# A change to a kernel

A Trainium2 kernel in raw Bass. Each change is traced through the code before it is run; then its result is given, and at the end why.

## The inputs

From the reference program:

~~~python
kernel_name = 'mk_decoder_postln_d2_seqx_r2_0e640f'
~~~

The reference program's inputs, by name, type and shape:

~~~text
x: float32 [8, 100, 512]
ctx_1024: float32 [8, 722, 512]
L0_attn_Wq: float32 [512, 512]
L0_attn_bq: float32 [512]
L0_attn_Wk: float32 [512, 512]
L0_attn_bk: float32 [512]
L0_attn_Wv: float32 [512, 512]
L0_attn_bv: float32 [512]
L0_attn_Wo: float32 [512, 512]
L0_attn_bo: float32 [512]
L0_xattn_WQ: float32 [512, 512]
L0_xattn_WK: float32 [512, 512]
L0_xattn_WV: float32 [512, 512]
L0_ffn_gate_w: float32 [512, 8]
L0_ffn_gate_b: float32 [8]
L0_ffn_w1: float32 [8, 512, 512]
L0_ffn_b1: float32 [8, 512]
L0_ffn_w2: float32 [8, 512, 512]
L0_ffn_b2: float32 [8, 512]
L0_ffn_w3: float32 [8, 512, 512]
L0_ffn_b3: float32 [8, 512]
L1_attn_Wq: float32 [512, 512]
L1_attn_Wk: float32 [512, 512]
L1_attn_Wv: float32 [512, 512]
L1_attn_Wo: float32 [512, 512]
L1_attn_W_down_kv: float32 [512, 128]
L1_attn_W_up_k: float32 [128, 512]
L1_attn_W_up_v: float32 [128, 512]
L1_xattn_Wq: float32 [1024, 512]
L1_xattn_bq: float32 [1024]
L1_xattn_Wk: float32 [1024, 512]
L1_xattn_bk: float32 [1024]
L1_xattn_Wv: float32 [1024, 512]
L1_xattn_bv: float32 [1024]
L1_xattn_Wo: float32 [512, 1024]
L1_xattn_bo: float32 [512]
L1_ffn_kernel: bfloat16 [512, 512]
L1_ffn_input_scale: float32 [1]
L1_ffn_kernel_scale: float32 [1]
L1_ffn_bias: bfloat16 [512]
~~~

## The kernel

This version passes the check below. Parts that the changes do not touch are left out, as marked.

~~~python
from contextlib import ExitStack
import numpy as np
import concourse.bass as bass
from concourse import mybir
ALU = mybir.AluOpType
ACT = mybir.ActivationFunctionType
AX = mybir.AxisListType
F32 = mybir.dt.float32
FR = mybir.dt.float32r
BF16 = mybir.dt.bfloat16
I32 = mybir.dt.int32
U32 = mybir.dt.uint32
P = 128
B, T, D = 8, 100, 512
S = 722
NH, HD = 16, 32
C = D // P
# ... lines 18 to 64 left out
    earlier = (np.arange(T)[:, None] < np.arange(T)[None, :]).astype(f)
# ... lines 66 to 83 left out
def program(nc, g, out):
    ctx = ExitStack()
    with ctx:
        def sb(name, shape, dt=F32, where=ctx):
            return where.enter_context(nc.sbuf_tensor(name, shape, dt))
# ... lines 89 to 93 left out
        def sem(name):
            held.append(nc.alloc_semaphore(name=name))
            return held[-1]
# ... lines 97 to 100 left out
        ps = ctx.enter_context(nc.psum_tensor("ps", [P, 8, 512], F32))
# ... lines 102 to 116 left out
        def product_stage(name, jobs, banks=8, first=0, ready=None, sync=None, vector=None, pool=None):
            filled, hi_done, lo_done = sem(name + "_filled"), sem(name + "_hi"), sem(name + "_lo")
            ready = ready or {}
            with nc.Block() as block:
# ... lines 121 to 132 left out
                def _(act):
                    for n, (emit, view, dst, bias, scale) in enumerate(jobs):
# ... lines 135 to 137 left out
                        nc.scalar.activation(to, src, ACT.Identity, bias=0.0 if bias is None else bias,
                                             scale=scale).then_inc(hi_done, 1)
# ... lines 140 to 203 left out
        def landed_first(landed, job):
            emit = job[0]
            def late(pe, view):
# ... lines 207 to 209 left out
        def fold_stage(name, chunks, a_rows, b_rows, dst, b_pair=None, extras=(), extra_jobs=()):
# ... lines 211 to 219 left out
            with nc.Block() as block:
# ... lines 221 to 265 left out
                def _(pe):
                    for k in range(chunks):
# ... lines 268 to 275 left out
                        for n, (column, rows_, lhs, rhs) in enumerate(extras):
                            mm = nc.tensor.matmul(ps[0:rows_, C, column:column + 1], lhs(k, ra[:, s, :], rb[:, s, :]),
                                                  rhs(k), start=(k == 0 and n == 0), stop=(k == chunks - 1),
                                                  skip_group_check=True)
# ... lines 280 to 295 left out
        def norm_stage(name, emit, residual, gain=None, turned=True, z=None, plain=None, sync=None,
                       scalar=None, vector=None, side=()):
            made, added, stat, aggr = (sem(f"{name}_{s}") for s in ("made", "added", "stat", "aggr"))
# ... lines 299 to 418 left out
        ph = ExitStack()
# ... lines 420 to 433 left out
        nothing = sb("nothing", [P, XW], F32, wst)
# ... lines 435 to 464 left out
        def add_bias(rows_landed, done, plus=None):
# ... lines 466 to 480 left out
        def front_stage():
# ... lines 482 to 486 left out
            made, biased, swapped, t1s, t2s, added, masked, widened = (sem("rope_" + n) for n in (
# ... lines 488 to 491 left out
            bank = lambda u: ps[:, 4 + at[u] % 4, :]
# ... lines 493 to 689 left out
        def first_attention_stage(q, k, v, phase, rows_landed, plus):
# ... lines 691 to 699 left out
            red, peaks, entered, ex, pv, summed, rc, spread, shared, yn, y_hi, y_lo, residual = (sem(f"att0_{s}") for s in (
                "max", "peaks", "entered", "exp", "values", "sums", "reciprocal", "spread", "shared", "y", "y_hi", "y_lo", "residual"))
            v_made, v_kept, made, added, stat, aggr, rooted, normed, flipped, hi_done, lo_done, folded, fold_hi, fold_lo = (
# ... lines 703 to 713 left out
            with nc.Block() as block:
# ... lines 715 to 720 left out
                def _(pe):
                    def scores(b):
# ... lines 723 to 734 left out
                        for c in range(C):
                            for r in range(HPC):
                                lanes = slice(r * HD, (r + 1) * HD)
                                mm = nc.tensor.matmul(ps[0:T, r, c * T:(c + 1) * T], q[lanes, c, b * T:(b + 1) * T],
                                                      k[lanes, c, b * T:(b + 1) * T], start=False, stop=True,
                                                      skip_group_check=True)
                                if c == C - 1:
                                    mm.then_inc(sc[r], 1)
                    def turned_scores(b, rs):
# ... lines 744 to 751 left out
                        for c in range(C):
                            for r in rs:
                                lanes = slice(r * HD, (r + 1) * HD)
                                mm = nc.tensor.matmul(turned_bank(r)[:, c * T:(c + 1) * T], k[lanes, c, b * T:(b + 1) * T],
                                                      q[lanes, c, b * T:(b + 1) * T], start=False, stop=True,
                                                      skip_group_check=True)
# ... lines 758 to 765 left out
                    def values(b):
# ... lines 767 to 776 left out
                        for c in range(C):
                            for r in range(HPC):
                                mm = nc.tensor.matmul(ps[r * HD:(r + 1) * HD, 6, C * T:(C + 1) * T], picks[0:T, c, :],
                                                      aT[:, b % 2, r, c, :], start=c == 0, stop=c == C - 1,
                                                      skip_group_check=True)
# ... lines 782 to 1029 left out
        def context_rows(name, qT, aT_out, scale, phase):
# ... lines 1031 to 1044 left out
            stored = [sem(f"{name}_stored{i}") for i in range(2)]
# ... lines 1046 to 1069 left out
            with nc.Block() as block:
# ... lines 1071 to 1156 left out
                def _(act):
                    def keep(b, js):
                        for j in js if b < B else ():
# ... lines 1160 to 1162 left out
                            if b >= 2 and j == 0:
                                act.wait_ge(scored, b - 1)
                                act.wait_ge(stored[b % 2], 16 * (b // 2))
# ... lines 1166 to 1170 left out
                    def split(b, pieces):
                        if b < B:
                            for i, rows_, j0, j1 in (PIECES[n] for n in pieces):
                                if i == 0:
                                    act.wait_ge(landed[b % RAWS], 32 * (b // RAWS + 1))
                                    if b >= 2:
                                        act.wait_ge(used, b - 1)
# ... lines 1178 to 1186 left out
                    def keep_p(b):
                        if b >= 2:
                            act.wait_ge(used, b - 1)
# ... lines 1190 to 1224 left out
                def _(dve):
                    def keep(b, js):
                        for j in js if b < B else ():
# ... lines 1228 to 1230 left out
                            if b >= 2 and j == BY_DVE[0]:
                                dve.wait_ge(scored, b - 1)
                                dve.wait_ge(stored[b % 2], 16 * (b // 2))
                            nc.vector.tensor_copy(ct[b % 2][:, :, j * P:j * P + keys(j)], tile_of(b, j)
                                                  ).then_inc(by_dve, 1)
                    def peaks(b):
# ... lines 1237 to 1239 left out
                        nc.vector.tensor_scalar(st[:, b % 2, 1:2], st[:, b % 2, 0:1], -scale, None,
                                                ALU.mult).then_inc(less, 1)
                    def share(b):
# ... lines 1243 to 1245 left out
                        nc.vector.tensor_scalar(pn[:, b % 2, :], pn[:, b % 2, :], st[:, b % 2, 3:4], None,
                                                ALU.mult).then_inc(even, 1)
                    def low_of_p(b):
                        if b >= 2:
                            dve.wait_ge(used, b - 1)
# ... lines 1251 to 1255 left out
                    def keep_natural(b):
                        dve.wait_ge(used, b + 1)
# ... lines 1258 to 1283 left out
        def context_columns(name, qT, aT_out, scale, phase, sums_out, qbk, rows_landed, beside):
            raw = raws
            ct = turned_ahead
            pk = sb(name + "_pk", [P, 2, KT, T], F32, phase)
            pT = sb(name + "_pT", [P, 2, KT, T], F32, phase)
            one = sb(name + "_one", [P, HD], F32, phase)
# ... lines 1290 to 1298 stand in the diff
                    for b in range(2, B):
                        if b >= RAWS:
                            sp.wait_ge(used, b - RAWS + 1)
                        load_context(sp, 1, b)
                        sp.wait_ge(scored, 2 * (b - 1))
                        load_turned(sp, b)
                @block.tensor
                def _(pe):
                    def scores(b):
# ... lines 1308 to 1310 left out
                        for i, rows_, j0, j1 in PARTS:
                            for j in range(j0, j1):
                                for k in range(C):
                                    mm = nc.tensor.matmul(ps[0:rows_, SB + i, (j - j0) * T:(j - j0 + 1) * T],
                                                          ct[b % 2][:, k, j * P:j * P + rows_], qT[:, k, b * T:(b + 1) * T],
                                                          start=k == 0, stop=k == C - 1, skip_group_check=True)
                            mm.then_inc(scored, 1)
                    def value(b, c):
                        if c == 0:
                            pe.wait_ge(even, b + 1)
                            pe.wait_ge(landed[b % RAWS], 32 * (b // RAWS + 1))
                            if b >= 1:
                                pe.wait_ge(a_kept, b)
                        for j in range(KT):
                            mm = nc.tensor.matmul(ps[:, VB, c * T:(c + 1) * T],
                                                  raw[b % RAWS][0:keys(j), j, c * P:(c + 1) * P],
                                                  pT[0:keys(j), b % 2, j, :], start=j == 0, stop=j == KT - 1,
                                                  skip_group_check=True)
                        if c == C - 1:
                            mm.then_inc(used, 1)
                            if b >= 1:
                                pe.wait_ge(counted, b)
                            for j in range(KT):
                                group = j % HPC
                                mm = nc.tensor.matmul(ps[group * HD:(group + 1) * HD, 5, 0:T], one[0:keys(j), :],
# ... lines 1336 to 1341 stand in the diff
                            scores(b + 1)
                        for c in range(C):
                            value(b, c)
                @block.scalar
                def _(act):
                    def expo(b):
                        act.wait_ge(less, b + 1)
                        for j in range(KT):
                            ins = nc.scalar.activation(pk[:, b % 2, j, :], pk[:, b % 2, j, :], ACT.Exp,
                                                       bias=st[:, b % 2, 1, j:j + 1], scale=scale)
                        ins.then_inc(ex, 1)
                    def keep_a(b):
                        act.wait_ge(used, b + 1)
                        nc.scalar.activation(aT_out[:, :, b * T:(b + 1) * T],
                                             ps[:, VB, 0:C * T].rearrange("p (c t) -> p c t", c=C),
                                             ACT.Identity).then_inc(a_kept, 1)
                    expo(0)
                    for b in range(B):
                        if b + 1 < B:
                            expo(b + 1)
                        keep_a(b)
# ... lines 1363 to 1368 stand in the diff
                        for i, rows_, j0, j1 in PARTS:
                            dve.wait_ge(scored, 2 * b + i + 1)
                            if b >= 2 and i == 0:
                                dve.wait_ge(even, b - 1)
                            nc.vector.tensor_tensor(
# ... lines 1374 to 1376 left out
                                ALU.add).then_inc(shifted, 1)
# ... lines 1378 to 1380 left out
                        nc.vector.tensor_scalar(st[:, b % 2, 1, :], st[:, b % 2, 0, :], -scale, None,
                                                ALU.mult).then_inc(less, 1)
                    def share(b):
# ... lines 1384 to 1386 left out
                        nc.vector.tensor_reduce(st[:, b % 2, 0, :], pk[:, b % 2], AX.X, ALU.add).then_inc(sums, 1)
# ... lines 1388 to 1390 left out
                        nc.vector.tensor_tensor(pT[:, b % 2], pk[:, b % 2],
                                                st[:, b % 2, 2, :].unsqueeze(2).to_broadcast([P, KT, T]),
                                                ALU.mult).then_inc(even, 1)
                    def count(b):
                        dve.wait_ge(summed, b + 1)
# ... lines 1396 to 1402 stand in the diff
                        if b + 1 < B:
                            shift(b + 1)
# ... lines 1405 to 1410 stand in the diff
        context_rows("ctx0", qT, a0, float(D) ** -0.5, st2)
        st2.close()
        qks.close()
        free_semaphores()
        late = ExitStack()
        n1, m1 = (sb_at("x1_" + n, [P, C, D], wv_at + 4 * C * D * i) for i, n in enumerate(("n1", "m1")))
        bvo = sb("x1_bvo", [P, D], F32, late)
        aux, uz, bb = sb("x1_aux", [P, C], F32, late), sb("x1_u", [P, C], F32, late), sb("x1_bb", [P, 1], F32, late)
        decay = sb("decay", [T, T], F32, late)
# ... lines 1420 to 1434 left out
        ph = ExitStack()
        indT = sb("indT", [E, N], FR, ph)
        chosen_at = nc.sbuf_base
        sb("chosen_fence", [P, N + 2 * D], F32, ph)
# ... lines 1439 to 1448 left out
        w_landed = [sem(f"ffn_landed{s}") for s in range(SLOTS)]
# ... lines 1450 to 1461 left out
        rows3 = sb_at("x1_rows", [3 * HD, D], shelf_at)
# ... lines 1463 to 1477 left out
        scattered = sem("rows_scattered")
# ... lines 1479 to 1507 left out
        chain, mm_s, lg_s = sem("gate_chain"), sem("gate_mm"), sem("gate_act")
# ... lines 1509 to 1522 left out
        folded, fold_kept = sem("folded"), sem("fold_kept")
# ... lines 1524 to 1542 left out
        with nc.Block() as block:
            CH = {}
            @block.vector
            def _(dve):
                done = [0]
# ... lines 1548 to 1603 left out
                step(nc.vector.tensor_tensor(square, by(tables["before"], E), across(tiles_of), ALU.mult))
# ... lines 1605 to 1638 left out
            def _(pe):
# ... lines 1640 to 1646 left out
                def fold_one(n):
                    kind, m = FOLD[n]
                    bank, cut = fold_bank(n), slice(m * P, (m + 1) * P)
                    if n >= 3:
                        pe.wait_ge(fold_kept, n - 2)
# ... lines 1652 to 1666 left out
                    elif kind == "rows":
                        pe.wait_ge(in_wq1, 16)
                        pe.wait_ge(in_wk1, 32)
                        pe.wait_ge(fold_kept, HC)
                        for k in range(HC):
                            for i, (key, rhs) in enumerate((("L1_xattn_bq", wk1[k // C][:, k % C, :]),
                                                            ("L1_xattn_bk", wq1[:, k, :]), ("L1_xattn_bv", woT[:, k, :]))):
                                mm = nc.tensor.matmul(bank[i * HD:(i + 1) * HD, :], col(key, k).to_broadcast([P, HD]), rhs,
                                                      start=k == 0, stop=k == HC - 1, skip_group_check=True)
                    elif kind == "cols":
                        pe.wait_ge(fold_kept, fold_at["rows", 0] + 1)
                        for i in range(2):
                            for c in range(C):
                                nc.tensor.matmul(bank[:, i * C + c:i * C + c + 1], rows3[:, c * P:(c + 1) * P],
                                                 ident[0:3 * HD, i * HD:i * HD + 1], start=True, stop=True,
                                                 skip_group_check=True)
                        for k in range(HC):
                            mm = nc.tensor.matmul(bank[:, 2 * C:2 * C + 1], col("L1_xattn_bq", k).to_broadcast([P, P]),
                                                  col("L1_xattn_bk", k), start=k == 0, stop=k == HC - 1, skip_group_check=True)
                    else:
                        mm = nc.tensor.matmul(bank, ident[0:3 * HD, 2 * HD:2 * HD + 1].to_broadcast([3 * HD, P]), rows3[:, :],
# ... lines 1688 to 1696 left out
                nc.tensor.matmul(ps[0:T, 3, 0:B * E], early[:, :], indh[:, :, :].rearrange("t b e -> t (b e)"),
                                 start=True, stop=False, skip_group_check=True)
                for b in range(B - 1):
                    n = B - 1 - b
                    mm = nc.tensor.matmul(ps[0:T, 3, (b + 1) * E:B * E].rearrange("t (b e) -> t b e", e=E),
                                          ones[:, 0:T], indh[:, b:b + 1, :].to_broadcast([T, n, E]),
                                          start=False, stop=b == B - 2, skip_group_check=True)
# ... lines 1704 to 1712 left out
            def _(act):
# ... lines 1714 to 1719 left out
                for n, (kind, m) in enumerate(FOLD):
                    act.wait_ge(folded, n + 1)
                    bank = fold_bank(n)
                    if kind == "rows":
                        to, src = rows3[:, :], bank[0:3 * HD, :]
                    elif kind == "cols":
                        nc.scalar.activation(aux[:], bank[:, 0:C], ACT.Identity)
# ... lines 1727 to 1733 stand in the diff
                    nc.scalar.activation(to, src, ACT.Identity).then_inc(fold_kept, 1)
                    if n == fold_at["rows", 0]:
                        act.wait_ge(in_wq1, 16)
                        act.wait_ge(in_wk1, 32)
                        for to, src, _low in SPLITS:
                            nc.scalar.activation(to, src, ACT.Identity).then_inc(split_hi, 1)
            @block.sync
            def _(sp):
# ... lines 1742 to 1745 left out
                sp.wait_ge(folded, fold_at["bvo", 0] + 1)
# ... lines 1747 to 1765 left out
        turned, kept, made, h1_kept, h2_kept, gated, gate_col, gate_rows, rows_kept, weighed, counted, v_flip, v_hi, v_lo, by_tile, tile_kept = (
            sem("ffn_" + s) for s in ("turned", "kept", "made", "h1_kept", "h2_kept", "gated", "gate_col", "gate_rows",
                                      "rows_kept", "weighed", "counted", "v_flip", "v_hi", "v_lo", "by_tile", "tile_kept"))
        summed, prep_hi, prep_lo = sem("kv_sum"), sem("prep_hi"), sem("prep_lo")
        sum_turned, sum_kept = sem("kv_sum_turned"), sem("kv_sum_kept")
# ... lines 1771 to 1776 left out
        def unit_made(eng, i, l):
            eng.wait_ge(made, unit_at[i, l] + 1)
# ... lines 1779 to 1781 left out
        with nc.Block() as block:
            @block.sync
            def _(sp):
# ... lines 1785 to 1790 left out
                for n in range(NL, len(units)):
                    expert = expert_of(sp, units[n][0])
                    if n >= SLOTS:
                        sp.wait_ge(made, n - SLOTS + 1)
# ... lines 1795 to 1804 left out
            def _(pe):
# ... lines 1806 to 1821 left out
                def turn_sum(c):
                    if c == 0:
                        pe.wait_ge(summed, 1)
                    else:
                        pe.wait_ge(sum_kept, c)
                    for k in range(C):
                        mm = nc.tensor.transpose(ps[:, 5, k * P:(k + 1) * P], rk[:, k, c * P:(c + 1) * P], ident[:, :])
                    mm.then_inc(sum_turned, 1)
                def fold_down(m):
                    if m == 0:
                        pe.wait_ge(sum_kept, C)
                    emit_products(nc.tensor, ps[:, 5, m * LAT:(m + 1) * LAT], [(sT[:, k, m * P:(m + 1) * P], rd[:, k, :])
                                                                               for k in range(C)])
                def layer(n):
# ... lines 1836 to 1841 left out
                    for m in range(C):
                        for k in range(C):
                            if l and m == 0:
                                pe.wait_ge((h1_kept, h2_kept)[l - 1], C * i + k + 1)
                            mm = nc.tensor.matmul(acc(n)[:, m, :], w[:, n % SLOTS, k, m * P:(m + 1) * P],
                                                  into[l][:, i % 2, k, :], start=k == 0, stop=k == C - 1,
                                                  skip_group_check=True)
                    mm.then_inc(made, 1)
# ... lines 1850 to 1866 left out
                pe.wait_ge(counted, C * MT)
# ... lines 1868 to 1872 left out
            def _(act):
# ... lines 1874 to 1879 left out
                def first_layer(n, i):
                    act.wait_ge(made, n + 1)
# ... lines 1882 to 1886 left out
                def total(i):
                    for m in range(C):
                        act.wait_ge(weighed, C * i + m + 1)
                        nc.scalar.activation(y[:, i % 2, m, :], y[:, i % 2, m, :], ACT.Relu,
                                             accum_out=vT[:, m, i:i + 1]).then_inc(counted, 1)
                keep(0)
                for n, (i, l) in enumerate(units):
# ... lines 1894 to 1903 left out
                    elif l == 1:
# ... lines 1905 to 1908 left out
                        if n in SUM_AT:
                            c = SUM_AT[n]
                            act.wait_ge(gated, UNDER_SUM)
                            act.wait_ge(sum_turned, c + 1)
                            nc.scalar.activation(sT[:, c, :], ps[:, 5, :], ACT.Identity).then_inc(sum_kept, 1)
# ... lines 1914 to 1923 left out
            def _(dve):
                def second_layer(n, i):
                    dve.wait_ge(made, n + 1)
                    if i >= 2:
                        unit_made(dve, i - 2, NL - 1)
                    for m in range(C):
                        nc.vector.tensor_scalar(h2[:, i % 2, m, :], acc(n)[:, m, :], bsel[:, m, i, 1:2], 0.0,
                                                ALU.add, ALU.max).then_inc(h2_kept, 1)
                def gate_of(i):
# ... lines 1933 to 1935 left out
                    nc.vector.tensor_reduce(gate[:, i % 2, :], gates[:, i % 2, :], AX.X, ALU.add).then_inc(gate_col, 1)
                def weigh(n, i):
                    dve.wait_ge(rows_kept, i + 1)
                    if i >= 2:
                        dve.wait_ge(counted, C * (i - 1))
                    dve.wait_ge(made, n + 1)
                    for m in range(C):
                        nc.vector.scalar_tensor_tensor(y[:, i % 2, m, :], acc(n)[:, m, :], bsel[:, m, i, 2:3], gate_row[:, i % 2, :],
                                                       ALU.add, ALU.mult).then_inc(weighed, 1)
                for n, (i, l) in enumerate(units):
# ... lines 1946 to 1951 left out
                    if n == PREP_AT:
                        dve.wait_ge(in_kv, 32)
                        nc.vector.tensor_tensor(rk[:], rk[:], rv[:], ALU.add).then_inc(summed, 1)
# ... lines 1955 to 1963 left out
            def _(pool):
                for i in range(MT):
# ... lines 1966 to 1968 left out
                    nc.gpsimd.tensor_tensor(gates[:, i % 2, :], rows_of_tile(i)[:, D:XW], mine[:, i, :],
                                            ALU.mult).then_inc(gated, 1)
        ff.close()
        picks, spreads = sb_at("picks1", [P, C, HD], picks_at), sb_at("spreads1", [P, C, P], picks_at + 4 * C * HD)
        assert 4 * C * (HD + P) <= 4 * 2 * C * P
# ... lines 1974 to 1980 left out
        ph.close()
        PIECE = C * D // B
        F8_LIMIT = -464.0
        k_tmp = [sb(f"k_quant{i}", [P, PIECE], F32, late) for i in range(2)]
        kq = sb("kernel", [P, C * D], BF16, late)
# ... lines 1986 to 1991 stand in the diff
        ph = ExitStack()
        qf_at = nc.sbuf_base
        qf, kf = sb("l1_q", [P, C, N], F32, ph), sb("l1_k", [P, C, N], F32, ph)
        v = sb("l1_v", [T, B, NH, VW], F32, ph)
        st1 = ExitStack()
# ... lines 1997 to 2003 left out
        high_m1, low_m1 = sem("m1_high"), sem("m1_low")
        def second_norm_stage():
            made, added, stat, aggr, rooted, normed, flipped, hi_done, lo_done, job_made, by_act, by_dve, wd_hi, wd_lo = (sem(f"norm2_{s}") for s in (
                "made", "added", "stat", "aggr", "rooted", "normed", "flipped", "hi", "lo", "job_made", "by_act", "by_dve",
# ... lines 2008 to 2015 left out
            JOB_BANKS = 3
# ... lines 2017 to 2020 left out
            def job_view(u):
                bank = ps[:, 5 + at[u] % JOB_BANKS, :]
                if u[0] == "v":
                    return bank[0:T, :]
                return bank[:, 0:HALF]
            with nc.Block() as block:
                block.sync(attention_loads)
                @block.tensor
                def _(pe):
                    def row(b):
                        if b >= 3:
                            pe.wait_ge(added, b - 2)
                        emit_products(nc.tensor, row_bank(b), [(chosen_tile[:, b * T:(b + 1) * T], Vn.hi[:, :]),
                                                               (chosen_tile[:, b * T:(b + 1) * T], Vn.lo[:, :])]).then_inc(made, 1)
# ... lines 2035 to 2098 left out
                def _(act):
                    def keep(u):
# ... lines 2101 to 2107 left out
                        nc.scalar.activation(to, job_view(u), ACT.Identity,
                                             scale=scale1 if u[0] == "q" else 1.0).then_inc(by_act, 1)
                    def norm(b):
                        act.wait_ge(rooted, 3 * b + 3)
                        nc.scalar.activation(x[0:T, b, :], x[0:T, b, :], ACT.Identity, bias=centre[:, b:b + 1],
                                             scale=rstd[0:T, b:b + 1]).then_inc(normed, 1)
# ... lines 2114 to 2197 left out
        def second_attention_stage(q, k, v, yT, phase, share_at):
# ... lines 2199 to 2206 left out
            made, added, stat, aggr, rooted, normed, flipped, hi_done, lo_done, q_made, q_kept = (sem(f"norm3_{s}") for s in (
# ... lines 2208 to 2218 left out
            bank = lambda key: ps[:, 4 + at[key] % 2, 0:C * T]
# ... lines 2220 to 2227 left out
            with nc.Block() as block:
# ... lines 2229 to 2236 left out
                def _(pe):
                    def scores(b):
                        for c in range(C):
                            for r in range(HPC):
# ... lines 2241 to 2243 left out
                                mm = nc.tensor.matmul(ps[0:T, r, c * T:(c + 1) * T], q[lanes, c, b * T:(b + 1) * T],
                                                      k[lanes, c, b * T:(b + 1) * T], start=True, stop=True,
                                                      skip_group_check=True)
# ... lines 2247 to 2255 left out
                    def values(b):
# ... lines 2257 to 2265 left out
                        for c in range(C):
                            for r in range(HPC):
                                mm = nc.tensor.matmul(ps[r * HD:(r + 1) * HD, 6, C * T:(C + 1) * T], picks[0:T, c, :],
                                                      aT[:, b % 2, r, c, :], start=c == 0, stop=c == C - 1,
                                                      skip_group_check=True)
# ... lines 2271 to 2348 left out
                def _(dve):
# ... lines 2350 to 2384 left out
                    def prepare():
# ... lines 2386 to 2388 left out
                        nc.vector.tensor_tensor(sc_in[:, 2:3], sc_in[:, 0:1], sc_k[:, 0:1], ALU.mult).then_inc(ones, 1)
# ... lines 2390 to 2483 left out
                def _(pool):
                    def fade(b, r):
                        pool.wait_ge(clip, unit(b, r))
                        e = E_[:, b % 2, r, :, :]
                        nc.gpsimd.tensor_tensor(e, e, decay[:, :].unsqueeze(1).to_broadcast([T, C, T]),
                                                ALU.mult).then_inc(faded, 1)
# ... lines 2490 to 2494 left out
                    def root(b):
                        pool.wait_ge(aggr, b + 1)
                        nc.gpsimd.tensor_scalar(rstd[0:T, b:b + 1], mv[0:T, b, 1:2], EPS, None, ALU.add).then_inc(rooted, 1)
# ... lines 2498 to 2509 left out
        second_attention_stage(qf, kf, v, yT, att, third + 4 * C * D)
        assert nc.sbuf_base <= picks_at
        att.close()
        ph.close()
# ... lines 2514 to 2519 stand in the diff
            v_, m_ = k_tmp[0][:], k_tmp[1][:]
            piece = kq[:, b * PIECE:(b + 1) * PIECE]
            steps = [lambda: nc.vector.tensor_scalar(v_, piece, sc_k[:, 1:2], None, ALU.mult)]
            steps += float8_steps(piece, v_, m_)
            for n, emit in enumerate(steps):
# ... lines 2525 to 2530 stand in the diff
        x16, xq, y16 = (sb(n, [T, B, D], BF16, ph) for n in ("x16", "xq", "y16"))
        xv, xm = (sb(n, [T, B, D], F32, ph) for n in ("x_scaled", "x_quant"))
        xqT = sb("xqT", [P, C, N], BF16, ph)
        over, bad = sb("f8_over", [T, B, 2], F32, ph), sb("f8_bad", [T, B, 2], F32, ph)
# ... lines 2535 to 2545 stand in the diff
            def _(pe):
                def context_out(b, ks):
                    if b >= B:
                        return
                    if b >= 3 and ks[0] == 0:
# ... lines 2551 to 2560 stand in the diff
                        pe.wait_ge(copied, b - 1)
                    bank = ps[:, 3 + b % 2, :].bitcast(BF16)
                    for c in range(C):
                        mm = nc.tensor.transpose(bank[:, c * T:(c + 1) * T], xq[:, b, c * P:(c + 1) * P], identB[0:T, 0:T])
                    mm.then_inc(turned, 1)
                def gemm(b):
                    pe.wait_ge(copied, b + 1)
                    if b >= 2:
# ... lines 2569 to 2574 stand in the diff
                    if b >= B - 2:
                        keep_array_busy(14 if b == B - 2 else 3)
                    turn(b)
                    if b >= B - 2:
                        keep_array_busy(3)
                    context_out(b + 3, (0,))
                    gemm(b)
                    context_out(b + 3, (1, 2, 3))
            @block.vector
# ... lines 2584 to 2589 stand in the diff
                    dve.wait_ge(stat, b + 1)
                    nc.vector.bn_aggr(mv[0:T, b, :], stats[0:T, b, :]).then_inc(aggr, 1)
                    dve.wait_ge(aggr, b + 1)
                    nc.vector.tensor_scalar(rstd[0:T, b:b + 1], mv[0:T, b, 1:2], EPS, None, ALU.add).then_inc(guarded, 1)
                def quantise(b):
# ... lines 2595 to 2599 left out
                    nc.vector.tensor_scalar(m_, m_, 2.0 ** -6, 1.5 * 2.0 ** 20, ALU.max, ALU.mult).then_inc(step_s, 1)
                    dve.wait_ge(step_s, 3 * b + 2)
                    dve.wait_ge(beyond, b + 1)
                    nc.vector.tensor_tensor(v_, v_, m_, ALU.add).then_inc(step_s, 1)
                    if b == LASTB:
# ... lines 2605 to 2607 left out
                def add_f8_bias(b):
                    dve.wait_ge(scaled, b + 1)
                    nc.vector.tensor_tensor(y16[:, b, :], y16[:, b, :], bias16[0:T, :], ALU.add).then_inc(biased, 1)
                    if b == LASTB:
                        dve.wait_ge(biased, b + 1)
                        dve.wait_ge(wide, b)
                        dve.wait_ge(normed, b + 1)
                        nc.vector.tensor_tensor(y32[:, b, :], x[0:T, b, :], y16[:, b, :], ALU.add).then_inc(wide, 1)
                def last_sums(b):
                    dve.wait_ge(wide, b + 1)
                    nc.vector.bn_stats(stats[0:T, b, :], y32[:, b, :]).then_inc(last_stat, 1)
                    dve.wait_ge(last_stat, b + 1)
                    nc.vector.bn_aggr(mv[0:T, b, :], stats[0:T, b, :]).then_inc(last_aggr, 1)
                    dve.wait_ge(last_aggr, b + 1)
                    nc.vector.tensor_scalar(rstd[0:T, b:b + 1], mv[0:T, b, 1:2], EPS, None, ALU.add).then_inc(last_guarded, 1)
                def last_norm(b):
# ... lines 2624 to 2629 stand in the diff
                    if b < B:
                        quantise(b)
                    if b + 2 < B:
                        add_rows(b + 2)
                    if 1 <= b <= B:
# ... lines 2635 to 2640 left out
            def _(pool):
# ... lines 2642 to 2645 left out
                def centred_root(b):
                    root(b, guarded, rooted)
                    pool.wait_ge(rooted, 2 * b + 1)
                    nc.gpsimd.tensor_scalar(centre[:, b:b + 1], mv[0:T, b, 0:1], rstd[0:T, b:b + 1], -1.0,
                                            ALU.mult, ALU.mult).then_inc(rooted, 1)
                def refuse(b):
                    pool.wait_ge(beyond, b + 1)
                    nc.gpsimd.tensor_scalar(bad[:, b, 0:1], over[:, b, 0:1], over[:, b, 1:2], 0.0, ALU.add, ALU.is_gt
                                            ).then_inc(refused, 1)
                    pool.wait_ge(refused, 2 * b + 1)
                    nc.gpsimd.tensor_scalar(bad[:, b, 1:2], bad[:, b, 0:1], 3e38, 3e38, ALU.mult, ALU.mult).then_inc(refused, 1)
                def take(b):
                    pool.wait_ge(step_s, 3 * (b + 1))
                    nc.gpsimd.tensor_tensor(xq[:, b, :], xv[:, b, :], xm[:, b, :], ALU.subtract).then_inc(taken, 1)
                def widen(b):
# ... lines 2661 to 2666 stand in the diff
                    if 0 < b and b + 1 < B:
                        centred_root(b + 1)
                    if b < B:
                        if b != LASTB:
                            take(b)
                        refuse(b)
                    if 1 <= b <= B and b - 1 != LASTB:
                        widen(b - 1)
                    if b >= 2:
                        root(b - 2, last_guarded, last_root)
            @block.scalar
            def _(act):
                def scale_in(b):
                    act.wait_ge(rooted, 2 * (b + 1))
                    nc.scalar.activation(x16[:, b, :], x[0:T, b, :], ACT.Identity, bias=centre[:, b:b + 1],
                                         scale=rstd[0:T, b:b + 1]).then_inc(rounded, 1)
                    act.wait_ge(rounded, b + 1)
                    nc.scalar.activation(xv[:, b, :], x16[:, b, :], ACT.Identity, scale=sc_in[0:T, 1:2]).then_inc(scaled_in, 1)
                def norm(b):
                    nc.scalar.activation(x[0:T, b, :], x[0:T, b, :], ACT.Identity, bias=centre[:, b:b + 1],
                                         scale=rstd[0:T, b:b + 1]).then_inc(normed, 1)
                def reach(b):
                    act.wait_ge(scaled_in, b + 1)
                    for i, (sign, left) in enumerate(((1.0, x16[:, b, :]), (-1.0, y16[:, b, :]))):
                        ins = nc.scalar.activation(left, xv[:, b, :], ACT.Relu, bias=limit[0:T, 0:1], scale=sign,
                                                   accum_out=over[:, b, i:i + 1])
                    ins.then_inc(beyond, 1)
# ... lines 2694 to 2697 left out
                def scale_out(b):
                    act.wait_ge(product, b + 1)
                    act.wait_ge(refused, 2 * (b + 1))
                    nc.scalar.activation(y16[:, b, :], ps[0:T, 5 + b % 2, :], ACT.Identity, bias=bad[:, b, 1:2],
                                         scale=sc_in[0:T, 2:3]).then_inc(scaled, 1)
# ... lines 2703 to 2713 left out
            def _(sp):
                for b in range(B):
                    sp.wait_ge(done, b + 1)
                    sp.dma_start(out[b], x[0:T, b, :]).then_inc(stored, 16)
                sp.wait_ge(stored, 16 * B)
# ... lines 2719 to 2734 left out
~~~

## The check

Each version is built for the chip and then run in the instruction-level simulator with its race detector on. The run must end, and the outputs must be finite and agree with the reference within bounds. A version can fail by a data race, a semaphore race, a deadlock, NaN or inf, wrong values, a read of memory that it has not written, or a refusal by the build. The simulator fills memory that was never written with NaN and refuses most reads of bytes that still belong to an earlier tile.

## Change 1, to the kernel above

~~~diff
--- before.py
+++ after.py
@@ -1290,9 +1290,9 @@
             st = sb(name + "_st", [P, 2, 3, KT], F32, phase)
             landed = ctx_landed[1]
             (zeroed, scored, shifted, peak, less, ex, sums, root, even, used, summed, counted,
-             a_kept, residual) = (sem(f"{name}_{s}") for s in (
+             a_kept, residual, sum_turned, sum_kept) = (sem(f"{name}_{s}") for s in (
                  "zeroed", "scored", "shifted", "peak", "less", "exp", "sums", "root", "even",
-                 "used", "rowsum", "counted", "a_kept", "residual"))
+                 "used", "rowsum", "counted", "a_kept", "residual", "sum_turned", "sum_kept"))
             with nc.Block() as block:
                 @block.sync
                 def _(sp):
@@ -1336,6 +1336,10 @@
                                                       pT[0:keys(j), b % 2, j, :], start=j < HPC, stop=j + HPC >= KT,
                                                       skip_group_check=True)
                             mm.then_inc(summed, 1)
+                            if b >= 1:
+                                if b >= 3:
+                                    pe.wait_ge(sum_kept, b - 2)
+                                turn_sum(b - 1).then_inc(sum_turned, 1)
                     scores(0)
                     for b in range(B):
                         if b + 1 < B:
@@ -1363,6 +1367,13 @@
                 @block.gpsimd
                 def _(pool):
                     add_bias(rows_landed, residual)
+                    for b in range(B - 1):
+                        pool.wait_ge(sum_kept, b + 1)
+                        if b >= 2:
+                            pool.wait_ge(residual, B + 2 * b - 2)
+                        weigh_value_bias(b).then_inc(residual, 1)
+                        pool.wait_ge(residual, B + 2 * b + 1)
+                        add_value_bias(b).then_inc(residual, 1)
                 @block.vector
                 def _(dve):
                     def shift(b):
@@ -1396,7 +1407,8 @@
                         nc.vector.tensor_copy(sums_out[:, b * T:(b + 1) * T], ps[:, 5, 0:T]).then_inc(counted, 1)
                     nc.vector.memset(pk[:, :, KT - 1, :], 0.0).then_inc(zeroed, 1)
                     nc.vector.memset(one[:], 1.0).then_inc(zeroed, 1)
-                    dve.wait_ge(zeroed, 2)
+                    nc.vector.memset(part[:], 1.0 / HD).then_inc(zeroed, 1)
+                    dve.wait_ge(zeroed, 3)
                     shift(0)
                     share(0)
                     for b in range(B):
@@ -1405,6 +1417,9 @@
                             share(b + 1)
                         beside(dve, b)
                         count(b)
+                        if b >= 1:
+                            dve.wait_ge(sum_turned, b)
+                            keep_sum(b - 1).then_inc(sum_kept, 1)
         rows_of = lambda w: (lambda k: w[k * P:(k + 1) * P, :])
         st2 = ExitStack()
         a0 = Pair(sb_at("x0_out_hi", [P, C, N], xf_at, FR), sb_at("x0_out_lo", [P, C, N], qk_at + 4 * C * N, FR))
@@ -1727,7 +1742,7 @@
                         nc.scalar.activation(uz[:], bank[:, C:2 * C], ACT.Identity)
                         to, src = bb[:], bank[:, 2 * C:2 * C + 1]
                     elif kind == "bvo":
-                        nc.scalar.activation(bvo[:], bank, ACT.Identity, scale=1.0 / HD).then_inc(fold_kept, 1)
+                        nc.scalar.activation(bvo[:], bank, ACT.Identity).then_inc(fold_kept, 1)
                         continue
                     else:
                         to, src = {"turn": woT, "n1": n1, "m1": m1}[kind][:, m, :], bank
@@ -1986,6 +2001,7 @@
         sc_in, sc_k = sb("s_in", [P, 4], F32, late), sb("s_k", [P, 4], F32, late)
         qbk = sb("x1_qbk", [P, N], F32, late)
         sumsT = sb("x1_sums", [P, N], F32, late)
+        part, row_sum = sb("x1_part", [P, 1], F32, late), sb("x1_row_sum", [T, B], F32, late)
         uzp = pair("x1_uz", [P, C], late)
         bias16, identB = sb("bias16", [P, D], BF16, late), sb("identB", [P, P], BF16, late)
         limit = sb("f8_limit", [P, 8], F32, late)
@@ -2514,6 +2530,7 @@
         free_semaphores()
         ph = ExitStack()
         sb("x1_qT_fence", [P, C, N], F32, ph)
+        weighed_bias = sb("x1_weighed_bias", [T, 2, D], F32, ph)
         st2 = ExitStack()
         k_step = sem("kernel_step")
         def kernel_piece(dve, b):
@@ -2525,6 +2542,16 @@
                 if b or n:
                     dve.wait_ge(k_step, len(steps) * b + n)
                 emit().then_inc(k_step, 1)
+        sum_column = lambda b: ps[0:T, (2, 6)[b % 2], 0:1]
+        def turn_sum(b):
+            return nc.tensor.matmul(sum_column(b), sumsT[:, b * T:(b + 1) * T], part[:, :], start=True, stop=True,
+                                    skip_group_check=True)
+        def keep_sum(b):
+            return nc.vector.tensor_copy(row_sum[:, b:b + 1], sum_column(b))
+        def weigh_value_bias(b):
+            return nc.gpsimd.tensor_scalar(weighed_bias[:, b % 2, :], bvo[0:T, :], row_sum[:, b:b + 1], None, ALU.mult)
+        def add_value_bias(b):
+            return nc.gpsimd.tensor_tensor(x[0:T, b, :], x[0:T, b, :], weighed_bias[:, b % 2, :], ALU.add)
         context_columns("ctx1", qT, xf, 64.0 ** -0.5, st2, sumsT, qbk, in_bo1, kernel_piece)
         assert nc.sbuf_base <= TOP - 4 * C * S * 2
         st2.close()
@@ -2535,11 +2562,11 @@
         y32 = sb_at("y32", [T, B, D], shelf_at)
         guarded, last_guarded = sem("end_guarded"), sem("end_last_guarded")
         (made, added, stat, aggr, rooted, normed, rounded, scaled_in, step_s, taken, turned, copied, product,
-         beyond, refused, scaled, biased, wide, last_stat, last_aggr, last_root, done, stored) = (
+         beyond, refused, scaled, biased, wide, last_stat, last_aggr, last_root, done, stored, sum_turned, sum_kept, residual) = (
             sem("end_" + s) for s in (
                 "made", "added", "stat", "aggr", "rooted", "normed", "rounded", "scaled_in", "step", "taken",
                 "turned", "copied", "product", "beyond", "refused", "scaled", "biased", "wide", "last_stat", "last_aggr",
-                "last_root", "done", "stored"))
+                "last_root", "done", "stored", "sum_turned", "sum_kept", "residual"))
         LASTB = B - 1
         with nc.Block() as block:
             @block.tensor
@@ -2551,10 +2578,9 @@
                         pe.wait_ge(added, b - 2)
                     for k in ks:
                         mm = nc.tensor.matmul(ps[0:T, b % 3, :], xf[:, k, b * T:(b + 1) * T], n1[:, k, :],
-                                              start=k == 0, stop=False)
+                                              start=k == 0, stop=k == C - 1)
                     if ks[-1] == C - 1:
-                        nc.tensor.matmul(ps[0:T, b % 3, :], sumsT[:, b * T:(b + 1) * T], bvo[:, :],
-                                         start=False, stop=True).then_inc(made, 1)
+                        mm.then_inc(made, 1)
                 def turn(b):
                     pe.wait_ge(taken, b + 1)
                     if b >= 2:
@@ -2569,6 +2595,7 @@
                         pe.wait_ge(scaled, b - 1)
                     emit_products(nc.tensor, ps[0:T, 5 + b % 2, :], [
                         (xqT[:, k, b * T:(b + 1) * T], kq[:, k * D:(k + 1) * D]) for k in range(C)]).then_inc(product, 1)
+                turn_sum(LASTB).then_inc(sum_turned, 1)
                 for b in range(3):
                     context_out(b, range(C))
                 for b in range(B):
@@ -2584,6 +2611,8 @@
             def _(dve):
                 def add_rows(b):
                     dve.wait_ge(made, b + 1)
+                    if b == LASTB:
+                        dve.wait_ge(residual, 2)
                     nc.vector.tensor_tensor(x[0:T, b, :], ps[0:T, b % 3, :], x[0:T, b, :], ALU.add).then_inc(added, 1)
                     dve.wait_ge(added, b + 1)
                     nc.vector.bn_stats(stats[0:T, b, :], x[0:T, b, :]).then_inc(stat, 1)
@@ -2624,6 +2653,8 @@
                     dve.wait_ge(last_root, b + 1)
                     nc.vector.tensor_scalar(x[0:T, b, :], y32[:, b, :], mv[0:T, b, 0:1], rstd[0:T, b:b + 1],
                                             ALU.subtract, ALU.mult).then_inc(done, 1)
+                dve.wait_ge(sum_turned, 1)
+                keep_sum(LASTB).then_inc(sum_kept, 1)
                 add_rows(0)
                 add_rows(1)
                 for b in range(B + 3):
@@ -2661,6 +2692,10 @@
                     pool.wait_ge(biased, b + 1)
                     pool.wait_ge(normed, b + 1)
                     nc.gpsimd.tensor_tensor(y32[:, b, :], x[0:T, b, :], y16[:, b, :], ALU.add).then_inc(wide, 1)
+                pool.wait_ge(sum_kept, 1)
+                weigh_value_bias(LASTB).then_inc(residual, 1)
+                pool.wait_ge(residual, 1)
+                add_value_bias(LASTB).then_inc(residual, 1)
                 centred_root(0)
                 centred_root(1)
                 for b in range(B + 2):
~~~

### Trace

1. The hunks, in order.
   - Hunk 1: semaphores `sum_turned`, `sum_kept` join `context_columns`.
   - Hunk 2: PE gains `turn_sum(b - 1)` after the row-sum matmuls, for b = 1..7.
   - Hunk 3: Pool gains a loop over b = 0..6, scaling `bvo` by `row_sum` and adding it to `x`.
   - Hunk 4: `part` is set to 1/HD, and the `zeroed` wait becomes 3.
   - Hunk 5: DVE gains `keep_sum(b - 1)`.
   - Hunk 6: `bvo` loses its 1/HD scale.
   - Hunks 7 to 9: `part`, `row_sum`, `weighed_bias` [T,2,D] and four helpers, using column 0 of PSUM banks 2 and 6.
   - Hunk 10: three semaphores in the end block.
   - Hunks 11 to 14: the `sumsT`/`bvo` matmul leaves `context_out`; row 7 is handled by `turn_sum`, `keep_sum` and two Pool instructions, and `add_rows(7)` waits on `residual`.

2. Is the algebra the same? Before, `sumsT` slice^T @ `bvo` contracted 128 partitions, with `bvo` carrying 1/32. The matmul `bank, ident[...].to_broadcast([3 * HD, P])` gives every partition of `bvo` the same row. So the old term for query t was (sum over p of sumsT[p,t])/32 times one row vector. Now `turn_sum` makes that scalar as [100,1], since `part` is [P,1] of 1/32 and `sumsT[:, b*T:(b+1)*T]` is [P,100]. Pool multiplies it by the unscaled `bvo[0:T, :]`. KT is 6, and groups j%4 = 0..3 write four blocks of 32 partitions, so all 128 rows of `sumsT` are written. The values agree up to fp32 rounding.

3. Is `sumsT` written before `turn_sum` reads it? At b = 1, PE passes `pe.wait_ge(counted, b)`, that is 1, so `count(0)` has finished columns 0..99. At b = 7 it waits 7, covering `count(6)`. Row 7 is read in the next Block, after DVE's `count(7)`. `part` is covered too: DVE waits `zeroed` 3 before `shift(0)`, and every `counted` increment comes after that wait.

4. Is each PSUM column reused safely? Sums 0, 2, 4, 6 use bank 2, and 1, 3, 5, 7 use bank 6. At b = 3, `turn_sum(2)` overwrites bank 2; PE first waits `sum_kept` 1, which is `keep_sum(0)`. At b = 7, `turn_sum(6)` waits 5, which is `keep_sum(4)`. DVE waits `sum_turned` b before `keep_sum(b - 1)`, so it never reads a sum that PE has not finished writing.

5. Do other accesses in the context block hit banks 2 or 6? The row sums use bank 5; values use `VB` and scores `SB + i`. The definitions of `SB` and `VB` are left out, and the expressions show no fault. This remains unconfirmed.

6. Can PE and DVE block each other? In DVE iteration b, `count(b)` needs `summed` b+1 and `keep_sum` needs `sum_turned` b, both from PE's `value(b)`. There PE needs `counted` b and, for b >= 3, `sum_kept` b-2, both from earlier DVE iterations. `shift(b + 1)` needs `scores(b + 1)`, issued before `value(b)`. No cycle appears. DVE iteration 7 ends with `sum_kept` = 7, exactly Pool's last wait.

7. Pool's counts rest on `add_bias` raising `residual` by B = 8; its body is left out. Given that, b = 0: weigh gives 9, wait 9, add gives 10. At b = 2 the wait is 8+4-2 = 10, which is `add_value_bias(0)`, the last reader of slot 0. At b = 6: wait 18; weigh makes 21, wait 21. Each wait before an add equals every increment issued so far, so `x` row b from `add_bias` and the fresh product are both complete. One engine raises the semaphore. The Trainium skill warns that consecutive Pool instructions do not order the Q7 cores; the explicit waits cover this dependency.

8. Are the operands legal? Pool touches only SBUF: `bvo`, `row_sum`, `weighed_bias`, `x`. DVE evacuates PSUM in fp32, as the Trainium skill's PSUM page allows. The scalar is a [T,1] fp32 operand at matching partitions. The stationary free size is 100 and the output [100,1].

9. End block, row 7. PE's first instruction writes bank 6 column 0 and raises `sum_turned`. DVE waits 1, copies, raises `sum_kept`. Pool waits 1, weighs into slot 1, waits `residual` 1, adds, reaching 2. `add_rows(7)`, reached in DVE iteration 5, waits 2. Each engine does this first, in the order PE, DVE, Pool, so no wait is circular.

10. Does bank 6 collide with `gemm(1)`, which writes `5 + b % 2` = 6? It waits `copied` 2, which descends from transposes of row 1, from `take(1)` on Pool. Pool issues that only after `pool.wait_ge(sum_kept, 1)`, so the DVE read is finished. Banks 0..2 take `context_out`; bank 2's last sum reader belonged to the earlier Block.

11. `context_out` after the removal: `stop=k == C - 1` closes the group at k = 3, and `mm.then_inc(made, 1)` fires once per b, whether ks is 0..3 or (1,2,3). No wait is removed. Dropping the `bvo` scale affects only its use as the bias row among the printed uses.

12. Names: `turn_sum`, `keep_sum` and `part` are bound before `context_columns` is called. The earlier `turn_sum(c)` is local to another PE body. The end block rebinds `sum_turned` and `sum_kept` at program level, after the context block is built with its own local ones.

13. Space: `weighed_bias` adds 4096 bytes per partition after the qT fence, and `late` grows by 36 bytes before padding. The stage is guarded by `assert nc.sbuf_base <= TOP - 4 * C * S * 2`. The end tiles shift up by these 4096 bytes and by the growth of `late` too; the addresses of the `sb_at` tiles are left out, so no total can be formed.

14. Weighing: no printed line yields a fault. The riskiest new access is the bank 2/6 sum column, closed against its own reuse by `pe.wait_ge(sum_kept, b - 2)` and against `gemm(1)` by the Pool chain. Residual doubt lies in `SB`, `VB`, the `add_bias` count and the shifted tiles. The forecast is a pass.

Verdict before the run: it passes the check (chance of passing: 79 in 100).

### Result

The version passed the check. It also gave the right result on a Trainium2 chip.

## Why change 1 passed

A near version failed with a data race:

~~~text
PsumBankConflict: PSUM bank conflict (core 0): PE WRITE(ps) and the earlier DVE READ(ps) both use PSUM bank 6, partitions 0-31, and nothing orders them: the earlier instruction is DVE instruction #785 and engine PE is only synchronized with DVE instructions through #784.
Prior Instruction I-11291 : DVE TensorCopy wait:S[ctx1_sum_turned]>=1 out=[dt.float32@x1_row_sum_set:[[8, 100], [1, 1]]] in=[dt.float32@ps_set+3072:[[4096, 100], [1, 1]]]  update:S[ctx1_sum_kept]++1
[cut]
~~~

From that version to this one:

~~~diff
--- before.py
+++ after.py
@@ -1338,4 +1338,6 @@
                             mm.then_inc(summed, 1)
                             if b >= 1:
+                                if b >= 3:
+                                    pe.wait_ge(sum_kept, b - 2)
                                 turn_sum(b - 1).then_inc(sum_turned, 1)
                     scores(0)
@@ -2541,9 +2543,10 @@
                     dve.wait_ge(k_step, len(steps) * b + n)
                 emit().then_inc(k_step, 1)
+        sum_column = lambda b: ps[0:T, (2, 6)[b % 2], 0:1]
         def turn_sum(b):
-            return nc.tensor.matmul(ps[0:T, 6, b:b + 1], sumsT[:, b * T:(b + 1) * T], part[:, :], start=True, stop=True,
+            return nc.tensor.matmul(sum_column(b), sumsT[:, b * T:(b + 1) * T], part[:, :], start=True, stop=True,
                                     skip_group_check=True)
         def keep_sum(b):
-            return nc.vector.tensor_copy(row_sum[:, b:b + 1], ps[0:T, 6, b:b + 1])
+            return nc.vector.tensor_copy(row_sum[:, b:b + 1], sum_column(b))
         def weigh_value_bias(b):
             return nc.gpsimd.tensor_scalar(weighed_bias[:, b % 2, :], bvo[0:T, :], row_sum[:, b:b + 1], None, ALU.mult)
~~~

The delicate spot is PSUM bank 6, or 2, shared by PE's `turn_sum` and DVE's `keep_sum`. In DVE's iteration b the order is `count(b)`, then `keep_sum(b - 1)`. PE's newest knowledge of DVE before `turn_sum(b - 1)` is `pe.wait_ge(counted, b)`, which reaches `count(b - 1)` but not the `keep_sum(b - 2)` issued right behind it.

The near version put every sum in bank 6, at column b. Its message fits: PE is "only synchronized with DVE instructions through #784", and #785 is the read. Offset 3072 is bank 6, column 0, so the reader is `keep_sum(0)` and the writer is likely `turn_sum(1)`. Different columns do not help: the PSUM page says a different address in the same bank and quadrant still collides.

Here `(2, 6)[b % 2]` puts the sum still being read in the other bank. The previous sum reader of the same bank is `keep_sum(b - 3)`, which `pe.wait_ge(sum_kept, b - 2)` waits for. That read also stands ahead of `count(b - 1)` on DVE's queue, so the alternation is the decisive part and the wait makes the order explicit. A version with the banks but without the wait is not shown. The passing run on the chip agrees.

The trace in hindsight. The forecast was right. Step 4 decided it: it ran the bank reuse through b = 3 and b = 7 with the right counts. It did not say why two banks are used here, namely that `counted` stops one DVE instruction short of the newest `keep_sum`.

Step 1 is false in its count: "Hunks 11 to 14" should be 11 to 15, since Pool's instructions for row 7 stand in a fifteenth hunk.

The recounts in steps 3, 6, 7, 9 and 13 hold, with `sum_kept` ending at 7, `residual` waits of 18 and 21 at b = 6, and 36 bytes. Step 5 (`SB`, `VB`), step 7 (the body of `add_bias`) and step 13 (the addresses) rested on left-out lines; the pass settles those doubts for this build.

To carry over. When a change lets one engine write PSUM results that another engine copies out, check order by bank and quadrant rather than column, and see whether the writer's newest wait reaches the last copy or only the instruction before it.
